# Gated cross-attention followed by a top-two mixture-of-experts feed-forward layer

A Trainium2 kernel in raw Bass, and a series of changes to it. Each change is traced through the code, then its result is given.

The kernel runs 32 batch entries through normalisation, cross-attention and a gated residual, then 16 row pairs of 512 rows through a routed feed-forward layer. Each engine has its own program, with a few steps unrolled, a register loop of two steps per trip, and an unrolled tail. Sync moves data, tensor does matmuls and transposes, scalar copies and exponentiates, vector does statistics, subtractions and reductions, and Pool does elementwise products and subtractions. Operands are split into a high and a low part so that three products usually stand for one. Order between engines comes from semaphores: `reach` waits for `per * index + n` on a counter, and `landed` waits for multiples of 16 on one of two load or store semaphores chosen by parity.

## The inputs

The reference program's inputs, by name, type and shape:

~~~text
x: float32 [32, 256, 256]
ctx_512: float32 [32, 77, 128]
g_xattn: float32 [1]
g_ffn: float32 [1]
L0_xattn_Wq: float32 [256, 256]
L0_xattn_bq: float32 [256]
L0_xattn_Wk: float32 [128, 256]
L0_xattn_bk: float32 [256]
L0_xattn_Wv: float32 [128, 256]
L0_xattn_bv: float32 [256]
L0_xattn_Wo: float32 [256, 256]
L0_xattn_bo: float32 [256]
L0_ffn_router: float32 [256, 8]
L0_ffn_experts_gate: float32 [8, 256, 128]
L0_ffn_experts_up: float32 [8, 256, 128]
L0_ffn_experts_down: float32 [8, 128, 256]
L0_ffn_shared_gate: float32 [256, 256]
L0_ffn_shared_up: float32 [256, 256]
L0_ffn_shared_down: float32 [256, 256]
~~~

## The kernel

This version passes the check below. Parts that the changes do not touch are left out, as marked.

~~~python
from contextlib import ExitStack
import concourse.bass as bass
from concourse import mybir
F32 = mybir.dt.float32
F32R = mybir.dt.float32r
U32 = mybir.dt.uint32
ALU = mybir.AluOpType
ACT = mybir.ActivationFunctionType
AX = mybir.AxisListType
P = 128
B, S, D = 32, 256, 256
LK, DC = 77, 128
HEADS, DK = 16, 16
NG, HPG = 4, 4
GW = HPG * LK
LE = LK + LK % 2
NB = -(-GW // P)
REST = GW - (NB - 1) * P
TPB = S // P
KD = D // P
E, DE, DS = 8, 128, 256
NCH = DS // P + E
NSH = DS // P
FW = NCH * P
PAIR = 2 * S
TPP = PAIR // P
NPAIR = B * S // PAIR
EPS = 1e-5
PEEL = 5
N_SMALL = 10
SCALE = DK ** -0.5
class Step:
    def __init__(self, k, off):
        self.k, self.off = k, off
    @property
    def index(self):
        return self.k * 2 + self.off
    @property
    def parity(self):
        return self.off % 2
    def plus(self, n):
        return Step(self.k, self.off + n)
    def count(self, per, n):
        return self.k * (2 * per) + (per * self.off + n)
def reach(eng, sem, step, per, n):
    if isinstance(step.k, int):
        if step.count(per, n) > 0:
            eng.wait_ge(sem, step.count(per, n))
    else:
        assert per * step.off + n > 0, "a register may hold zero"
        eng.wait_ge(sem, step.count(per, n))
def landed(eng, sems, step, n=1):
    value = step.k * (16 * n) + (step.off // 2 + 1) * (16 * n)
    if isinstance(step.k, int):
        if value > 0:
            eng.wait_ge(sems[step.parity], value)
    else:
        assert step.off // 2 + 1 > 0, "a register may hold zero"
        eng.wait_ge(sems[step.parity], value)
def f32(ap):
    return ap.bitcast(F32)
def build(nc, x, ctx_in, g_xattn, g_ffn, Wq, bq, Wk, bk, Wv, bv, Wo, bo, router,
          e_gate, e_up, e_down, s_gate, s_up, s_down, ident_in, mask_in, iota_in, out):
    with ExitStack() as ctx:
        def sb(name, shape, dt=F32):
            return ctx.enter_context(nc.sbuf_tensor(name, shape, dt))
        def sem(name):
            return ctx.enter_context(nc.semaphore(name))
# ... lines 69 to 78 left out
        eps = sb("eps", [P, TPP])
        gate = sb("gate", [P, 4])
        wq = sb("wq", [P, 2, KD, D], F32R)
        wk = sb("wk", [P, 2, NG, P], F32R)
# ... lines 83 to 87 left out
        wd = sb("wd", [P, 2, NCH, D], F32R)
        xin = sb("xin", [P, 2, TPB, D])
        cin = sb("cin", [LK, 2, DC])
        xres = sb("xres", [P, 2, TPB, D])
        xbias = sb("xbias", [P, TPB, D])
        x1b = sb("x1b", [P, 2, TPB, D])
        stats = sb("stats", [P, TPP, 6])
        mv = sb("mv", [P, TPP, 2])
        rstd = sb("rstd", [P, TPP])
        xh = sb("xh", [P, TPB, D])
        xT = sb("xT", [P, 2, KD, S], F32R)
        cT = sb("cT", [P, 2, 2, NB * P], F32R)
# ... lines 100 to 117 left out
        def over_pr(*dims):
            n = 1
            for d in dims:
                n *= d
            taken[0] += n
            flat = pr[:].rearrange("p a t g n -> p (a t g n)")[:, taken[0] - n:taken[0]]
            names = "abc"[:len(dims)]
            return flat.rearrange(f"p ({' '.join(names)}) -> p {' '.join(names)}", **dict(zip(names, dims))) \
                if len(dims) > 1 else flat
# ... lines 127 to 140 left out
        psS = ctx.enter_context(nc.psum_tensor("psS", [P, 4, 512], F32))
        psT = ctx.enter_context(nc.psum_tensor("psT", [P, 2, 512], F32))
        psM = ctx.enter_context(nc.psum_tensor("psM", [P, 2, 512], F32))
        x1_dram = nc.dram_tensor("x1_scratch", (B * S, D), F32, kind="Internal").ap()
# ... lines 145 to 149 left out
        a_st = [sem("a_st0"), sem("a_st1")]
        (a_stat, a_mv, a_eps, a_rstd, a_xh, a_xTp, a_xThi, a_xTlo, a_cTp, a_cThi, a_cTlo, a_q, a_qf, a_qhi,
         a_qlo, a_k, a_kt, a_kthi, a_ktlo, a_kbhi, a_kblo, a_s, a_mx, a_sub, a_exp, a_den, a_rden, a_pn,
         a_pTp, a_pThi, a_pTlo, a_o, a_otmp, a_of, a_ohi, a_olo, a_v, a_vm, a_vhi, a_vlo, a_wo,
         a_xb, a_x1) = [sem("a_" + n) for n in (
            "stat mv eps rstd xh xTp xThi xTlo cTp cThi cTlo q qf qhi qlo k kt kthi ktlo kbhi kblo s mx "
            "sub exp den rden pn pTp pThi pTlo o otmp of ohi olo v vm vhi vlo wo xb x1").split()]
        b_x = [sem("b_x0"), sem("b_x1")]
        b_st = [sem("b_st0"), sem("b_st1")]
        (b_stat, b_mv, b_eps, b_rstd, b_xh, b_xTp, b_xThi, b_xTlo, b_lgp, b_lgT, b_lgt, b_lg, b_top, b_topi,
         b_topf, b_sub, b_exp, b_sum, b_inv, b_hot, b_sel, b_cf, b_g, b_u, b_sil, b_h, b_hhi, b_hlo, b_y,
         b_acc) = [sem("b_" + n) for n in (
            "stat mv eps rstd xh xTp xThi xTlo lgp lgT lgt lg top topi topf sub exp sum inv hot sel cf "
            "g u sil h hhi hlo y acc").split()]
        block = ctx.enter_context(nc.Block())
        stage = [pr[:, i].rearrange("p t g n -> p (t g n)") for i in range(2)]
        rows = lambda w: w.rearrange("(k p) n -> p k n", p=P)
        one = lambda t, i: t[:, i].rearrange("p a b -> p (a b)") if len(t.shape) == 4 else t[:, i]
        jobs = [([(rows(Wq), 0, (KD, D))], lambda i: one(wq, i), KD * D),
                ([(Wk.rearrange("p (g n) -> p g n", g=NG), 64 * r, (NG, P, 64)) for r in range(2)],
                 lambda i: one(wk, i), NG * P),
# ... lines 171 to 173 left out
        for w_s, w_e, target in ((s_gate, e_gate, wg), (s_up, e_up, wu)):
            for k in range(KD):
                jobs.append(([(w_s[k * P:(k + 1) * P, :], 0, None),
                              (w_e[:, k * P:(k + 1) * P, :].rearrange("e p d -> p e d"), DS, (E, DE))],
                             lambda i, k=k, target=target: target[:, i, k, :], FW))
        for h in range(2):
            n0, n1 = (0, 5) if h == 0 else (5, NCH)
            parts = ([(rows(s_down), 0, (NSH, D))] if h == 0 else [])
            m0 = NSH if h == 0 else n0
            parts.append((e_down[m0 - NSH:n1 - NSH].rearrange("e p d -> p e d"), (m0 - n0) * D, (n1 - m0, D)))
            jobs.append((parts, lambda i, n0=n0, n1=n1: wd[:, i, n0:n1, :].rearrange("p a b -> p (a b)"),
                         (n1 - n0) * D))
        def staged(n):
            parts, target, width = jobs[n]
            v = stage[n % 2][:, 0:width]
            return v.rearrange("p (a b) -> p a b", a=KD) if n == 4 else v
        job_parts = [sum(len(j[0]) for j in jobs[n % 2:n + 1:2]) for n in range(len(jobs))]
        @block.sync
        def _(sp):
            def load_x(b):
                reach(sp, a_xh, b, 1, -1)
                reach(sp, a_cTp, b, 1, -1)
                sp.dma_start(xin[:, b.parity], x[b.index].rearrange("(t p) d -> p t d", p=P)
                             ).then_inc(a_x[b.parity], 16)
                sp.dma_start(cin[:, b.parity], ctx_in[b.index]).then_inc(a_x[b.parity], 16)
            def load_res(b):
                reach(sp, a_xb, b, 1, -1)
                sp.dma_start(xres[:, b.parity], x[b.index].rearrange("(t p) d -> p t d", p=P)
                             ).then_inc(a_res[b.parity], 16)
            def store_x1(b):
                reach(sp, a_x1, b, 1, 1)
                sp.dma_start(x1_dram[bass.ds(b.index * S, S), :].rearrange("(t p) d -> p t d", p=P),
                             x1b[:, b.parity]).then_inc(a_st[b.parity], 16)
            def load_x1(p):
                landed(sp, b_st, p.plus(-2))
                sp.dma_start(x1p[:, p.parity],
                             x1_dram[bass.ds(p.index * PAIR, PAIR), :].rearrange("(t p) d -> p t d", p=P)
                             ).then_inc(b_x[p.parity], 16)
            def store_out(p):
                reach(sp, b_acc, p, NCH - NSH + 1, NCH - NSH + 1)
                sp.dma_start(out[bass.ds(p.index * PAIR, PAIR), :].rearrange("(t p) d -> p t d", p=P),
                             x1p[:, p.parity]).then_inc(b_st[p.parity], 16)
            load_x(Step(0, 0))
            small = [(ident[:], ident_in), (mask[:], mask_in), (iota[:], iota_in),
# ... lines 218 to 223 left out
                     (bo_g[:], bo.rearrange("(a b) -> a b", a=1).partition_broadcast(P))]
            for dst, src in small:
                sp.dma_start(dst, src, allow_slow_non_contiguous=True).then_inc(w_in, 16)
            for n, (parts, target, width) in enumerate(jobs):
                if n >= 2:
                    sp.wait_ge(w_lo, n - 1)
                for src, at, dims in parts:
                    dst = stage[n % 2]
                    if dims is None:
                        dst = dst[:, at:at + src.shape[1]]
                    elif len(dims) == 2:
                        dst = dst[:, at:at + dims[0] * dims[1]].rearrange("p (a b) -> p a b", a=dims[0])
                    else:
                        dst = dst[:, 0:dims[0] * dims[1]].rearrange("p (a b) -> p a b", a=dims[0])[
                            :, :, at:at + dims[2]]
                    sp.dma_start(dst, src).then_inc(w_stage[n % 2], 16)
            load_x(Step(0, 1))
            def iteration(i):
                last = isinstance(i.k, int)
                if not last or i.off + 2 < B:
                    load_x(i.plus(2))
                if not last or 1 <= i.off <= B:
                    load_res(i.plus(-1))
                if not last or i.off >= 2:
                    store_x1(i.plus(-2))
            for i in range(PEEL):
                iteration(Step(0, i))
            with sp.Fori(0, (B - 3 - PEEL) // 2) as k:
                iteration(Step(k, PEEL))
                iteration(Step(k, PEEL + 1))
            for i in range(B - 3, B + 2):
                iteration(Step(0, i))
            landed(sp, a_st, Step(0, B - 2))
            landed(sp, a_st, Step(0, B - 1))
            load_x1(Step(0, 0))
            load_x1(Step(0, 1))
            store_out(Step(0, 0))
            with sp.Fori(0, (NPAIR - 2) // 2) as k:
                for off in (1, 2):
                    load_x1(Step(k, off + 1))
                    store_out(Step(k, off))
            store_out(Step(0, NPAIR - 1))
            landed(sp, b_st, Step(0, NPAIR - 2))
            landed(sp, b_st, Step(0, NPAIR - 1))
        @block.tensor
        def _(pe):
            mm = nc.tensor.matmul
            def scores(i):
                for s in range(4):
                    t, hh = s // 2, s % 2
                    if s == 0:
                        reach(pe, a_qhi, i, 1, 1)
                        reach(pe, a_qlo, i, 2, 2)
                        reach(pe, a_kbhi, i, 1, 1)
                        reach(pe, a_kblo, i, 1, 1)
                    reach(pe, a_sub, i, 4, s - 1)
                    for g2 in range(2):
                        g = 2 * hh + g2
                        for part in range(2):
                            last = mm(psS[:, 2 * (s % 2) + g2, 0:GW], qst[:, g, t * P:(t + 1) * P],
                                      kbd[:, part, g].rearrange("p k j -> p (k j)"),
                                      start=(part == 0), stop=(part == 1))
                    last.then_inc(a_s, 1)
            def out_proj(i):
                reach(pe, a_ohi, i, 1, 1)
                reach(pe, a_olo, i, 1, 1)
                reach(pe, a_pTlo, i, 6, 6)
                for t in range(TPB):
                    n = 0
                    for m in range(KD):
                        for a, w in ((0, 0), (0, 1), (1, 0)):
                            last = mm(psT[:, 1, t * D:(t + 1) * D], oT[:, a, m, t * P:(t + 1) * P],
                                      wo[:, w, m, :], start=(n == 0), stop=(n == 5))
                            n += 1
                last.then_inc(a_wo, 1)
            def front(b):
                reach(pe, a_xh, b, 1, 1)
                reach(pe, a_otmp, b, 1, -2)
                reach(pe, a_of, b, 1, -2)
                for k in range(KD):
                    for t in range(TPB):
                        last = nc.tensor.transpose(psM[:, 0, k * S + t * P:k * S + (t + 1) * P],
                                                   xh[:, t, k * P:(k + 1) * P], ident[:])
                last.then_inc(a_xTp, 1)
                landed(pe, a_x, b, 2)
                nc.tensor.transpose(psM[:, 1, 0:LK], cin[:, b.parity], ident[0:LK, 0:LK]).then_inc(a_cTp, 1)
                reach(pe, a_xThi, b, 1, 1)
                reach(pe, a_xTlo, b, 1, 1)
                for m in range(KD):
                    n = 0
                    for k in range(KD):
                        for w, a in ((0, 0), (1, 0), (0, 1)):
                            last = mm(psM[:, 0, m * S:(m + 1) * S], wq[:, w, k, m * P:(m + 1) * P],
                                      xT[:, a, k, :], start=(n == 0), stop=(n == 5))
                            n += 1
                last.then_inc(a_q, 1)
                reach(pe, a_cThi, b, 1, 1)
                reach(pe, a_cTlo, b, 1, 1)
                for g in range(NG):
                    for n, (w, a) in enumerate(((0, 0), (1, 0), (0, 1))):
                        last = mm(psM[:, 1, g * LE:(g + 1) * LE], wk[:, w, g, :], cT[:, b.parity, a, 0:LE * HPG:HPG],
                                  start=(n == 0), stop=(n == 2))
                last.then_inc(a_k, 1)
            def values(b):
                reach(pe, a_cThi, b, 1, 1)
                reach(pe, a_cTlo, b, 1, 1)
                reach(pe, a_pTlo, b.plus(-1), 6, 6)
                for blk in range(NB):
                    for n, (a, w) in enumerate(((0, 0), (0, 1), (1, 0))):
                        last = mm(psT[:, blk // 2, (blk % 2) * D:(blk % 2 + 1) * D],
                                  cT[:, b.parity, a, blk * P:(blk + 1) * P], wv[:, w, :], start=(n == 0), stop=(n == 2))
                last.then_inc(a_v, 1)
            def attend(b):
# ... lines 337 to 366 left out
                last.then_inc(a_o, 1)
            def iteration(i):
                last = isinstance(i.k, int)
                if not last or i.off < B:
                    scores(i)
                if not last or i.off >= 2:
                    out_proj(i.plus(-2))
                if not last or i.off + 1 < B:
                    front(i.plus(1))
                if not last or 1 <= i.off <= B:
                    nxt = i.plus(1) if (not last or i.off + 1 < B) else Step(0, B - 1)
                    reach(pe, a_qf, nxt, 1, 1)
                    reach(pe, a_kt, nxt, 1, 1)
                    attend(i.plus(-1))
                if not last or i.off < B:
                    values(i)
            pe.wait_ge(w_lo, 2)
            pe.wait_ge(w_hi, 2)
            pe.wait_ge(w_in, 16 * N_SMALL)
            pe.wait_ge(w_lo, len(jobs))
            pe.wait_ge(w_bias, 2)
            n = 0
            for m in range(KD):
                for a, w in ((0, 0), (0, 1), (1, 0)):
                    last = mm(psT[:, 0, 0:D], bv_b[:, a, m, :], wo[:, w, m, :], start=(n == 0), stop=(n == 5))
                    n += 1
            last.then_inc(w_bvwo, 1)
            front(Step(0, 0))
            for i in range(PEEL):
                iteration(Step(0, i))
            with pe.Fori(0, (B - 1 - PEEL) // 2) as k:
                iteration(Step(k, PEEL))
                iteration(Step(k, PEEL + 1))
            for i in range(B - 1, B + 2):
                iteration(Step(0, i))
            def transposes(p):
                reach(pe, b_xh, p, 1, 1)
                reach(pe, b_lg, p, 1, 0)
                for k in range(KD):
                    for t in range(TPP):
                        last = nc.tensor.transpose(psM[:, k, t * P:(t + 1) * P],
                                                   xh2[:, t, k * P:(k + 1) * P], ident[:])
                    last.then_inc(b_xTp, 1)
            def route(p):
                reach(pe, b_xThi, p, 2, 2)
                reach(pe, b_xTlo, p, 2, 2)
                n = 0
                for k in range(KD):
                    for w, a in ((0, 0), (1, 0), (0, 1)):
                        last = mm(psM[:, 0, :], wr[:, w, k, :], x2T[:, p.parity, a, k, :],
                                  start=(n == 0), stop=(n == 5))
                        n += 1
                last.then_inc(b_lgp, 1)
            def route_back(p):
                if isinstance(p.k, int):
                    reach(pe, b_lgT, p, 1, 1)
                for t in range(TPP):
                    last = nc.tensor.transpose(psM[:, 1, t * E:(t + 1) * E], lgT[:, t * P:(t + 1) * P],
                                               ident[0:E, 0:E])
                last.then_inc(b_lgt, 1)
# ... lines 427 to 473 left out
            pair(Step(0, 0), True, True)
            with pe.Fori(0, (NPAIR - 2) // 2) as k:
                pair(Step(k, 1), True, True)
                pair(Step(k, 2), True, True)
            pair(Step(0, NPAIR - 1), False, False)
        @block.scalar
        def _(act):
            act.wait_ge(w_in, 16 * N_SMALL)
            nc.scalar.activation(gains[:, 2:4], gains[:, 0:2], ACT.Tanh).then_inc(w_gain, 1)
            for n, (parts, target, width) in enumerate(jobs):
                act.wait_ge(w_stage[n % 2], 16 * job_parts[n])
                if n == 4:
                    act.wait_ge(w_zero, 1)
                nc.scalar.copy(target(0), staged(n)).then_inc(w_hi, 1)
            def front_x(b):
                reach(act, a_xTp, b, 1, 1)
                reach(act, a_q, b, 1, 0)
                nc.scalar.copy(xT[:, 0].rearrange("p a b -> p (a b)"), psM[:, 0, :]).then_inc(a_xThi, 1)
                reach(act, a_cTp, b, 1, 1)
                reach(act, a_v, b, 1, -1)
                nc.scalar.copy(cT[:, b.parity, 0, 0:GW].rearrange("p (k j) -> p k j", j=HPG),
                               psM[:, 1, 0:LK].unsqueeze(2).broadcast_to([P, LK, HPG])).then_inc(a_cThi, 1)
            def front_q(b):
                reach(act, a_q, b, 1, 1)
                reach(act, a_qlo, b, 2, 0)
                for m in range(KD):
                    last = nc.scalar.activation(qf[:, m, :], psM[:, 0, m * S:(m + 1) * S], ACT.Identity,
                                                bias=bq_c[:, m:m + 1])
                last.then_inc(a_qf, 1)
                reach(act, a_s, b, 4, 0)
                reach(act, a_qf, b, 1, 1)
                for r in range(2):
                    rs = slice(64 * r, 64 * r + 64)
                    last = nc.scalar.copy(qst[rs, r::2, :], qf[rs, :, :])
                last.then_inc(a_qhi, 1)
                reach(act, a_kt, b, 1, 1)
                reach(act, a_kbhi, b, 1, 0)
                nc.scalar.copy(kt2[:, 0], kt[:]).then_inc(a_kthi, 1)
                reach(act, a_ktlo, b, 1, 1)
                for j in range(HPG):
                    last = nc.scalar.activation(kbd[:, 1, :, :, j], f32(kt2[:, 1]), ACT.Copy,
                                                scale=mask[:, 0, j:j + 1])
                last.then_inc(a_kblo, 1)
            def exps(i, s):
                t, hh = s // 2, s % 2
                reach(act, a_sub, i, 4, s + 1)
                v = pr[:, i.parity, t, 2 * hh:2 * hh + 2, :]
                nc.scalar.activation(v, v, ACT.Exp, scale=SCALE).then_inc(a_exp, 1)
            def attend(b):
                for s in range(2 * NB):
                    t, blk = s // NB, s % NB
                    rs = slice(0, P if blk < NB - 1 else REST)
                    reach(act, a_pTp, b, 6, s + 1)
                    if s == 0:
                        reach(act, a_o, b, 1, 0)
                    nc.scalar.copy(pT[rs, 0, NG * blk:NG * (blk + 1), t * P:(t + 1) * P],
                                   psT[rs, s % 2, :].rearrange("p (g n) -> p g n", g=NG)).then_inc(a_pThi, 1)
                reach(act, a_o, b, 1, 1)
                reach(act, a_of, b, 1, 0)
                nc.scalar.copy(otmp[:], psM[64:P, :, :]).then_inc(a_otmp, 1)
            def attend_hi(b):
                reach(act, a_of, b, 1, 1)
                reach(act, a_wo, b, 1, 0)
                nc.scalar.copy(oT[:, 0], of[:]).then_inc(a_ohi, 1)
            def values(b):
                reach(act, a_vm, b, 1, 1)
                reach(act, a_o, b, 1, 0)
                nc.scalar.copy(vbd[:, :, 0, :], vm[:].rearrange("p a j d -> p a (j d)")).then_inc(a_vhi, 1)
            def iteration(i):
                last = isinstance(i.k, int)
                if not last or i.off < B:
                    for s in range(4):
                        exps(i, s)
                if not last or i.off + 1 < B:
                    front_x(i.plus(1))
                    front_q(i.plus(1))
                if not last or 1 <= i.off <= B:
                    attend(i.plus(-1))
                if not last or i.off < B:
                    values(i)
                if not last or 1 <= i.off <= B:
                    attend_hi(i.plus(-1))
            act.wait_ge(w_zero, 4)
            front_x(Step(0, 0))
            front_q(Step(0, 0))
            for i in range(PEEL):
                iteration(Step(0, i))
            with act.Fori(0, (B - 1 - PEEL) // 2) as k:
                iteration(Step(k, PEEL))
                iteration(Step(k, PEEL + 1))
            for i in range(B - 1, B + 2):
                iteration(Step(0, i))
            def hi(p):
                for k in range(KD):
                    reach(act, b_xTp, p, 2, k + 1)
                    nc.scalar.copy(x2T[:, p.parity, 0, k, :], psM[:, k, :]).then_inc(b_xThi, 1)
            def logits(p):
                reach(act, b_lgp, p, 1, 1)
                reach(act, b_lgt, p, 1, 0)
                nc.scalar.copy(lgT[:], psM[0:E, 0, :]).then_inc(b_lgT, 1)
            def exp(p):
                reach(act, b_sub, p, 1, 1)
                nc.scalar.activation(ex[:], ex[:], ACT.Exp).then_inc(b_exp, 1)
            def chunk(p, m):
                reach(act, b_g, p, NCH, m + 1)
                reach(act, b_h, p, NCH, m - 1)
                nc.scalar.activation(sil[m % 2], psS[:, 2 * (m % 2), :], ACT.Silu).then_inc(b_sil, 1)
                reach(act, b_h, p, NCH, m + 1)
                reach(act, b_y, p, NCH, m - 1)
                nc.scalar.copy(h2[:, m % 2, 0, :], hf[:, m % 2, :]).then_inc(b_hhi, 1)
            def pair(p, prep):
                for m in range(NCH):
                    chunk(p, m)
                    if prep and m == 4:
                        hi(p.plus(1))
                    if prep and m == 5:
                        logits(p.plus(1))
                    if prep and m == 7:
                        exp(p.plus(1))
# ... lines 593 to 595 left out
            pair(Step(0, 0), True)
            with act.Fori(0, (NPAIR - 2) // 2) as k:
                pair(Step(k, 1), True)
                pair(Step(k, 2), True)
            pair(Step(0, NPAIR - 1), False)
        @block.vector
        def _(dve):
            V = nc.vector
            V.memset(f32(wr[:]), 0.0).then_inc(w_zero, 1)
            V.memset(eps[:], EPS).then_inc(w_zero, 1)
            V.memset(half_neg[:], -0.5).then_inc(w_zero, 1)
            V.memset(f32(cT[:]), 0.0).then_inc(w_zero, 1)
            dve.wait_ge(w_in, 16 * N_SMALL)
            bv_cols = bv_c[:].unsqueeze(2).broadcast_to([P, KD, P])
            V.tensor_copy(bv_b[:, 0], bv_cols).then_inc(w_bias, 1)
            dve.wait_ge(w_bias, 1)
            V.tensor_tensor(bv_b[:, 1], bv_cols, f32(bv_b[:, 0]), ALU.subtract).then_inc(w_bias, 1)
            def stats_of(b, src, done):
                for t in range(TPB):
                    V.bn_stats(stats[:, t, :], src[:, t, :]).then_inc(a_stat, 1)
                reach(dve, a_stat, b, TPB, TPB)
                V.memset(gate[:, 0:1], 0.0)
                for t in range(TPB):
                    last = V.bn_aggr(mv[:, t, :], stats[:, t, :])
                last.then_inc(done, 1)
            def norm_stats(b):
                landed(dve, a_x, b, 2)
                stats_of(b, xin[:, b.parity], a_mv)
            def norm(b):
                reach(dve, a_rstd, b, 1, 1)
                reach(dve, a_mv, b, 1, 1)
                reach(dve, a_xTp, b, 1, 0)
                for t in range(TPB):
                    last = V.tensor_scalar(xh[:, t, :], xin[:, b.parity, t, :], mv[:, t, 0:1], rstd[:, t:t + 1],
                                           ALU.subtract, ALU.mult)
                last.then_inc(a_xh, 1)
            def split_weights():
                for n, (parts, target, width) in enumerate(jobs):
                    dve.wait_ge(w_hi, n + 1)
                    V.tensor_tensor(target(1), staged(n), f32(target(0)), ALU.subtract
                                    ).then_inc(w_lo, 1)
                dve.wait_ge(w_lo, len(jobs))
            def shift(i, s):
                t, hh = s // 2, s % 2
# ... lines 640 to 647 left out
                V.tensor_tensor(
                    pr[:, i.parity, t, 2 * hh:2 * hh + 2, :].rearrange("p g (k j) -> p g k j", j=HPG),
                    bank.rearrange("p g (k j) -> p g k j", j=HPG),
                    mx[:, s % 2, :].rearrange("p (g j) -> p g j", g=2).unsqueeze(2).broadcast_to([P, 2, LK, HPG]),
                    ALU.subtract).then_inc(a_sub, 1)
            def sums(i, t):
                reach(dve, a_exp, i, 4, 2 * t + 2)
                reach(dve, a_rden, i, 2, t - 1)
                V.tensor_reduce(den[:, t, :], pr[:, i.parity, t].rearrange("p g (k j) -> p g j k", j=HPG),
                                AX.X, ALU.add).then_inc(a_den, 1)
                reach(dve, a_den, i, 2, t + 1)
                reach(dve, a_pn, i, 2, t - 1)
                V.reciprocal(rden[:, t, :], den[:, t, :]).then_inc(a_rden, 1)
            def residual(i):
                reach(dve, a_wo, i, 1, 1)
                reach(dve, a_xb, i, 1, 1)
                landed(dve, a_st, i.plus(-2))
                V.scalar_tensor_tensor(x1b[:, i.parity].rearrange("p a b -> p (a b)"), psT[:, 1, :],
                                       gains[:, 2:3], xbias[:].rearrange("p a b -> p (a b)"),
                                       ALU.mult, ALU.add).then_inc(a_x1, 1)
            def front(b):
                reach(dve, a_xThi, b, 1, 1)
                V.tensor_tensor(xT[:, 1].rearrange("p a b -> p (a b)"), psM[:, 0, :],
                                f32(xT[:, 0]).rearrange("p a b -> p (a b)"), ALU.subtract).then_inc(a_xTlo, 1)
                reach(dve, a_cThi, b, 1, 1)
                V.tensor_tensor(cT[:, b.parity, 1, 0:GW].rearrange("p (k j) -> p k j", j=HPG),
                                psM[:, 1, 0:LK].unsqueeze(2).broadcast_to([P, LK, HPG]),
                                f32(cT[:, b.parity, 0, 0:GW]).rearrange("p (k j) -> p k j", j=HPG), ALU.subtract
                                ).then_inc(a_cTlo, 1)
                reach(dve, a_k, b, 1, 1)
                reach(dve, a_kthi, b, 1, 0)
                reach(dve, a_ktlo, b, 1, 0)
                V.tensor_tensor(kt[:], psM[:, 1, 0:NG * LE].rearrange("p (g k) -> p g k", g=NG)[:, :, 0:LK],
                                bk_c[:].unsqueeze(2).broadcast_to([P, NG, LK]), ALU.add).then_inc(a_kt, 1)
                reach(dve, a_kthi, b, 1, 1)
                reach(dve, a_kt, b, 1, 1)
                reach(dve, a_kblo, b, 1, 0)
                V.tensor_tensor(kt2[:, 1], kt[:], f32(kt2[:, 0]), ALU.subtract).then_inc(a_ktlo, 1)
            def attend(b):
                for s in range(2 * NB):
# ... lines 688 to 690 left out
                    V.tensor_tensor(pT[rs, 1, NG * blk:NG * (blk + 1), t * P:(t + 1) * P],
                                    psT[rs, s % 2, :].rearrange("p (g n) -> p g n", g=NG),
                                    f32(pT[rs, 0, NG * blk:NG * (blk + 1), t * P:(t + 1) * P]), ALU.subtract
                                    ).then_inc(a_pTlo, 1)
                reach(dve, a_otmp, b, 1, 1)
# ... lines 696 to 701 left out
            def values(b):
                reach(dve, a_v, b, 1, 1)
                reach(dve, a_vlo, b, 1, 0)
                V.tensor_tensor(vm[:], psT[:].rearrange("p a b -> p (a b)")[:, 0:NB * D].rearrange(
                                    "p (a j d) -> p a j d", j=HPG, d=DK),
                                mask[:, 1].unsqueeze(1).unsqueeze(3).broadcast_to([P, NB * NG, HPG, DK]), ALU.mult
                                ).then_inc(a_vm, 1)
            def iteration(i):
                last = isinstance(i.k, int)
                if not last or i.off + 1 < B:
                    norm_stats(i.plus(1))
                if not last or i.off < B:
                    for s in range(4):
                        shift(i, s)
                        if s == 1 and (not last or i.off + 1 < B):
                            norm(i.plus(1))
                    sums(i, 0)
                if not last or i.off >= 2:
                    residual(i.plus(-2))
                if not last or i.off < B:
                    sums(i, 1)
                if not last or i.off + 1 < B:
                    front(i.plus(1))
                if not last or 1 <= i.off <= B:
                    attend(i.plus(-1))
                if not last or i.off < B:
                    values(i)
            norm_stats(Step(0, 0))
            norm(Step(0, 0))
            split_weights()
            dve.wait_ge(w_zero, 4)
            dve.wait_ge(w_gain, 1)
            dve.wait_ge(w_bvwo, 1)
            V.tensor_tensor(bo_g[:], psT[:, 0, 0:D], bo_g[:], ALU.add).then_inc(w_bias, 1)
            dve.wait_ge(w_bias, 3)
            V.tensor_scalar(bo_g[:], bo_g[:], gains[:, 2:3], None, ALU.mult).then_inc(w_bias, 1)
            front(Step(0, 0))
            for i in range(PEEL):
                iteration(Step(0, i))
            with dve.Fori(0, (B - 1 - PEEL) // 2) as k:
                iteration(Step(k, PEEL))
                iteration(Step(k, PEEL + 1))
            for i in range(B - 1, B + 2):
                iteration(Step(0, i))
            def stats2(p):
                landed(dve, b_x, p)
                for t in range(TPP):
                    V.bn_stats(stats[:, t, :], x1p[:, p.parity, t, :]).then_inc(b_stat, 1)
                reach(dve, b_stat, p, TPP, TPP)
                V.memset(gate[:, 1:2], 0.0)
                for t in range(TPP):
                    last = V.bn_aggr(mv[:, t, :], stats[:, t, :])
                last.then_inc(b_mv, 1)
            def norm2(p):
                reach(dve, b_rstd, p, 1, 1)
                reach(dve, b_mv, p, 1, 1)
                reach(dve, b_xTp, p, 2, 0)
                for t in range(TPP):
                    last = V.tensor_scalar(xh2[:, t, :], x1p[:, p.parity, t, :], mv[:, t, 0:1], rstd[:, t:t + 1],
                                           ALU.subtract, ALU.mult)
                last.then_inc(b_xh, 1)
            def lo(p):
                for k in range(KD):
                    reach(dve, b_xThi, p, 2, k + 1)
                    V.tensor_tensor(x2T[:, p.parity, 1, k, :], psM[:, k, :], f32(x2T[:, p.parity, 0, k, :]),
                                    ALU.subtract).then_inc(b_xTlo, 1)
            def top2(p):
                reach(dve, b_lgt, p, 1, 1)
                V.tensor_copy(lg[:], psM[:, 1, 0:TPP * E].rearrange("p (t e) -> p t e", t=TPP)).then_inc(b_lg, 1)
                reach(dve, b_lg, p, 1, 1)
                V.memset(gate[:, 2:3], 0.0)
                for t in range(TPP):
                    last = V.max(top[:, t, :], lg[:, t, :])
                last.then_inc(b_top, 1)
                reach(dve, b_top, p, 1, 1)
                V.memset(gate[:, 3:4], 0.0)
                for t in range(TPP):
                    last = V.max_index(topi[:, t, :], top[:, t, :], lg[:, t, :])
                last.then_inc(b_topi, 1)
                V.tensor_tensor(ex[:], lg[:], top[:, :, 0:1].broadcast_to([P, TPP, E]), ALU.subtract
                                ).then_inc(b_sub, 1)
                reach(dve, b_topi, p, 1, 1)
# ... lines 784 to 804 left out
            def hidden(p, m):
                c = m % 2
                reach(dve, b_sil, p, NCH, m + 1)
                reach(dve, b_u, p, NCH, m + 1)
                reach(dve, b_hlo, p, NCH, m - 1)
                V.tensor_tensor(hf[:, c, :], psS[:, 2 * c + 1, :], sil[c], ALU.mult).then_inc(b_h, 1)
                reach(dve, b_hhi, p, NCH, m + 1)
                V.tensor_tensor(h2[:, c, 1, :], hf[:, c, :], f32(h2[:, c, 0, :]), ALU.subtract
                                ).then_inc(b_hlo, 1)
# ... lines 814 to 852 left out
            pair(Step(0, 0), True, True)
            with dve.Fori(0, (NPAIR - 2) // 2) as k:
                pair(Step(k, 1), True, True)
                pair(Step(k, 2), True, True)
            pair(Step(0, NPAIR - 1), False, False)
        @block.gpsimd
        def _(pool):
            G = nc.gpsimd
            def inv_std(step, n, mv_done, eps_done, rstd_done):
                reach(pool, mv_done, step, 1, 1)
                G.tensor_tensor(rstd[:, 0:n], mv[:, 0:n, 1], eps[:, 0:n], ALU.add).then_inc(eps_done, 1)
                reach(pool, eps_done, step, 1, 1)
                G.tensor_tensor(rstd[:, 0:n], rstd[:, 0:n], half_neg[:, 0:n], ALU.pow).then_inc(rstd_done, 1)
            def normalise(i, t):
                reach(pool, a_rden, i, 2, t + 1)
                for g2 in range(0, NG, 2):
                    v = pr[:, i.parity, t, g2:g2 + 2].rearrange("p g (k j) -> p g k j", j=HPG)
                    last = G.tensor_tensor(v, v, rden[:, t, HPG * g2:HPG * (g2 + 2)].rearrange("p (g j) -> p g j", g=2
                                           ).unsqueeze(2).broadcast_to([P, 2, LK, HPG]), ALU.mult)
                last.then_inc(a_pn, 1)
            def bias(b):
                landed(pool, a_res, b)
                reach(pool, a_x1, b, 1, 0)
                G.tensor_tensor(xbias[:], xres[:, b.parity], bo_g[:].unsqueeze(1).broadcast_to([P, TPB, D]),
                                ALU.add).then_inc(a_xb, 1)
            def front(b):
                reach(pool, a_qhi, b, 1, 1)
                reach(pool, a_s, b, 4, 0)
                reach(pool, a_pn, b, 2, 0)
                for r in range(2):
                    rs, ro = slice(64 * r, 64 * r + 64), slice(64 * (1 - r), 64 * (1 - r) + 64)
                    G.tensor_tensor(qst[ro, r::2, :], qf[rs, :, :], f32(qst[rs, r::2, :]), ALU.subtract
                                    ).then_inc(a_qlo, 1)
                    reach(pool, a_qlo, b, 2, r + 1)
                reach(pool, a_kthi, b, 1, 1)
                G.tensor_tensor(kbd[:, 0].rearrange("p g k j -> p (g k) j"),
                                f32(kt2[:, 0]).rearrange("p g k -> p (g k)").unsqueeze(2).broadcast_to([P, NG * LK, HPG]),
                                mask[:, 0].unsqueeze(1).broadcast_to([P, NG * LK, HPG]), ALU.mult
                                ).then_inc(a_kbhi, 1)
            def attend(b):
                reach(pool, a_ohi, b, 1, 1)
                G.tensor_tensor(oT[:, 1], of[:], f32(oT[:, 0]), ALU.subtract).then_inc(a_olo, 1)
            def values(b):
                reach(pool, a_vhi, b, 1, 1)
                G.tensor_tensor(vbd[:, :, 1, :], vm[:].rearrange("p a j d -> p a (j d)"), f32(vbd[:, :, 0, :]),
                                ALU.subtract).then_inc(a_vlo, 1)
            def iteration(i):
                last = isinstance(i.k, int)
                if not last or i.off + 1 < B:
                    inv_std(i.plus(1), TPB, a_mv, a_eps, a_rstd)
                if not last or i.off >= 2:
                    bias(i.plus(-2))
                if not last or i.off < B:
                    normalise(i, 0)
                    normalise(i, 1)
                if not last or i.off + 1 < B:
                    front(i.plus(1))
                if not last or i.off < B:
                    values(i)
                if not last or 1 <= i.off <= B:
                    attend(i.plus(-1))
            pool.wait_ge(w_zero, 3)
            inv_std(Step(0, 0), TPB, a_mv, a_eps, a_rstd)
            front(Step(0, 0))
            pool.wait_ge(w_bias, 4)
            for i in range(PEEL):
                iteration(Step(0, i))
            with pool.Fori(0, (B - 1 - PEEL) // 2) as k:
                iteration(Step(k, PEEL))
                iteration(Step(k, PEEL + 1))
            for i in range(B - 1, B + 2):
                iteration(Step(0, i))
            inv_std(Step(0, 0), TPP, b_mv, b_eps, b_rstd)
            inv_std(Step(0, 1), TPP, b_mv, b_eps, b_rstd)
            with pool.Fori(0, (NPAIR - 2) // 2) as k:
                inv_std(Step(k, 2), TPP, b_mv, b_eps, b_rstd)
                inv_std(Step(k, 3), TPP, b_mv, b_eps, b_rstd)
_INS = ['x', 'ctx_512', 'g_xattn', 'g_ffn', 'L0_xattn_Wq', 'L0_xattn_bq', 'L0_xattn_Wk', 'L0_xattn_bk',
        'L0_xattn_Wv', 'L0_xattn_bv', 'L0_xattn_Wo', 'L0_xattn_bo', 'L0_ffn_router', 'L0_ffn_experts_gate',
        'L0_ffn_experts_up', 'L0_ffn_experts_down', 'L0_ffn_shared_gate', 'L0_ffn_shared_up',
        'L0_ffn_shared_down']
def kernel(**inputs):
    import numpy as np
    import concourse.bacc as bacc
    from concourse.bass_utils import run_bass_kernel_spmd
    nc = bacc.Bacc("TRN2", target_bir_lowering=False, num_devices=1)
# ... lines 939 to 943 left out
    arrays["expert_numbers"] = np.tile(np.arange(E, dtype=np.float32), (P, 1))
    args = [nc.dram_tensor("in_" + n, a.shape, mybir.dt.from_np(a.dtype), kind="ExternalInput").ap()
            for n, a in arrays.items()]
    out = nc.dram_tensor("out", (B * S, D), F32, kind="ExternalOutput").ap()
# ... lines 948 to 951 left out
~~~

## The check

Each version is built for the chip and then run in the instruction-level simulator with its race detector on. The run must end, and the outputs must be finite and agree with the reference within bounds. A version can fail by a data race (a PSUM bank conflict among them), a semaphore race, a deadlock, NaN or inf, wrong values, a read of memory that it has not written, or a refusal by the build. The simulator fills memory that was never written with NaN and refuses most reads of bytes that still belong to an earlier tile.

## Change 1, to the kernel above

~~~diff
--- before.py
+++ after.py
@@ -187,7 +187,8 @@
             parts, target, width = jobs[n]
             v = stage[n % 2][:, 0:width]
             return v.rearrange("p (a b) -> p a b", a=KD) if n == 4 else v
-        job_parts = [sum(len(j[0]) for j in jobs[n % 2:n + 1:2]) for n in range(len(jobs))]
+        job_parts = [sum(len(j[0]) for j in jobs[:n + 1]) for n in range(len(jobs))]
+        N_SMALL = 11
         @block.sync
         def _(sp):
             def load_x(b):
@@ -236,7 +237,7 @@
                     else:
                         dst = dst[:, 0:dims[0] * dims[1]].rearrange("p (a b) -> p a b", a=dims[0])[
                             :, :, at:at + dims[2]]
-                    sp.dma_start(dst, src).then_inc(w_stage[n % 2], 16)
+                    sp.dma_start(dst, src).then_inc(w_in, 16)
             load_x(Step(0, 1))
             def iteration(i):
                 last = isinstance(i.k, int)
~~~

The change makes the weight loads increment `w_in` instead of `w_stage`, makes `job_parts` a running total over all jobs, and sets `N_SMALL` to 11 inside `build`. Two things are to be checked: whether each scalar-engine wait on `w_stage[n % 2]` for `16 * job_parts[n]` is met by some increment, and whether `w_in` at `16 * N_SMALL` implies that every small load has landed.

The weight-load line in the sync block now ends `.then_inc(w_in, 16)`, so the increment that fed `w_stage[n % 2]` is gone. The scalar engine's first job still waits for `16 * job_parts[0]`, which is 16. That wait has lost its producer and would hold back `w_hi`, then `w_lo`, then sync. It stands behind the scalar engine's own `w_in` wait, though, and vector's `w_in` wait does not depend on it, so these two `w_in` waits are met first.

The ten small loads add 160 to `w_in`. Job 0 has one part and job 1 has two, and sync issues all three before its first `w_lo` wait at `n == 2`. Thirteen transfers, worth 208, can be in flight while vector waits for `16 * 11 = 176`. The DMA page of the Trainium skill says that with a shared semaphore a later transfer's increments can fill an earlier one's count. Any eleven of the thirteen meet 176, so the wait may pass with two small loads outstanding: a semaphore race.

Verdict: it fails with a semaphore race.

Result: the version failed with a semaphore race.

~~~text
SemaphoreRace: DVE (I-3720) waits for semaphore $100 w_in >= 176, which can be met by SP (I-54) (incremented it to 16), SP (I-55) (incremented it to 32), SP (I-56) (incremented it to 48), SP (I-57) (incremented it to 64), SP (I-58) (incremented it to 80), SP (I-59) (incremented it to 96), SP (I-60) (incremented it to 112), SP (I-61) (incremented it to 128), SP (I-62) (incremented it to 144), SP (I-63) (incremented it to 160), SP (I-64) (incremented it to 176) and also by SP (I-56) (incremented it to 48), SP (I-57) (incremented it to 64), SP (I-58) (incremented it to 80), SP (I-59) (incremented it to 96), SP (I-60) (incremented it to 112), SP (I-61) (incremented it to 128), SP (I-62) (incremented it to 144), SP (I-63) (incremented it to 160), SP (I-64) (incremented it to 176), SP (I-65) (incremented it to 192), SP (I-66) (incremented it to 208): on hardware the wait may pass after either.
~~~

## Change 2, to the kernel above

~~~diff
--- before.py
+++ after.py
@@ -26,7 +26,6 @@
 TPP = PAIR // P
 NPAIR = B * S // PAIR
 EPS = 1e-5
-PEEL = 5
 N_SMALL = 10
 SCALE = DK ** -0.5
 class Step:
@@ -47,7 +46,7 @@
         if step.count(per, n) > 0:
             eng.wait_ge(sem, step.count(per, n))
     else:
-        assert per * step.off + n > 0, "a register may hold zero"
+        assert per * step.off + n >= 0
         eng.wait_ge(sem, step.count(per, n))
 def landed(eng, sems, step, n=1):
     value = step.k * (16 * n) + (step.off // 2 + 1) * (16 * n)
@@ -55,7 +54,7 @@
         if value > 0:
             eng.wait_ge(sems[step.parity], value)
     else:
-        assert step.off // 2 + 1 > 0, "a register may hold zero"
+        assert step.off // 2 + 1 >= 0
         eng.wait_ge(sems[step.parity], value)
 def f32(ap):
     return ap.bitcast(F32)
@@ -246,11 +245,11 @@
                     load_res(i.plus(-1))
                 if not last or i.off >= 2:
                     store_x1(i.plus(-2))
-            for i in range(PEEL):
+            for i in range(3):
                 iteration(Step(0, i))
-            with sp.Fori(0, (B - 3 - PEEL) // 2) as k:
-                iteration(Step(k, PEEL))
-                iteration(Step(k, PEEL + 1))
+            with sp.Fori(0, (B - 6) // 2) as k:
+                iteration(Step(k, 3))
+                iteration(Step(k, 4))
             for i in range(B - 3, B + 2):
                 iteration(Step(0, i))
             landed(sp, a_st, Step(0, B - 2))
@@ -273,7 +272,7 @@
                     t, hh = s // 2, s % 2
                     if s == 0:
                         reach(pe, a_qhi, i, 1, 1)
-                        reach(pe, a_qlo, i, 2, 2)
+                        reach(pe, a_qlo, i, 1, 1)
                         reach(pe, a_kbhi, i, 1, 1)
                         reach(pe, a_kblo, i, 1, 1)
                     reach(pe, a_sub, i, 4, s - 1)
@@ -392,11 +391,11 @@
                     n += 1
             last.then_inc(w_bvwo, 1)
             front(Step(0, 0))
-            for i in range(PEEL):
+            for i in range(3):
                 iteration(Step(0, i))
-            with pe.Fori(0, (B - 1 - PEEL) // 2) as k:
-                iteration(Step(k, PEEL))
-                iteration(Step(k, PEEL + 1))
+            with pe.Fori(0, (B - 4) // 2) as k:
+                iteration(Step(k, 3))
+                iteration(Step(k, 4))
             for i in range(B - 1, B + 2):
                 iteration(Step(0, i))
             def transposes(p):
@@ -495,7 +494,7 @@
                                psM[:, 1, 0:LK].unsqueeze(2).broadcast_to([P, LK, HPG])).then_inc(a_cThi, 1)
             def front_q(b):
                 reach(act, a_q, b, 1, 1)
-                reach(act, a_qlo, b, 2, 0)
+                reach(act, a_qlo, b, 1, 0)
                 for m in range(KD):
                     last = nc.scalar.activation(qf[:, m, :], psM[:, 0, m * S:(m + 1) * S], ACT.Identity,
                                                 bias=bq_c[:, m:m + 1])
@@ -556,11 +555,11 @@
             act.wait_ge(w_zero, 4)
             front_x(Step(0, 0))
             front_q(Step(0, 0))
-            for i in range(PEEL):
+            for i in range(3):
                 iteration(Step(0, i))
-            with act.Fori(0, (B - 1 - PEEL) // 2) as k:
-                iteration(Step(k, PEEL))
-                iteration(Step(k, PEEL + 1))
+            with act.Fori(0, (B - 4) // 2) as k:
+                iteration(Step(k, 3))
+                iteration(Step(k, 4))
             for i in range(B - 1, B + 2):
                 iteration(Step(0, i))
             def hi(p):
@@ -736,11 +735,11 @@
             dve.wait_ge(w_bias, 3)
             V.tensor_scalar(bo_g[:], bo_g[:], gains[:, 2:3], None, ALU.mult).then_inc(w_bias, 1)
             front(Step(0, 0))
-            for i in range(PEEL):
+            for i in range(3):
                 iteration(Step(0, i))
-            with dve.Fori(0, (B - 1 - PEEL) // 2) as k:
-                iteration(Step(k, PEEL))
-                iteration(Step(k, PEEL + 1))
+            with dve.Fori(0, (B - 4) // 2) as k:
+                iteration(Step(k, 3))
+                iteration(Step(k, 4))
             for i in range(B - 1, B + 2):
                 iteration(Step(0, i))
             def stats2(p):
@@ -878,12 +877,10 @@
             def front(b):
                 reach(pool, a_qhi, b, 1, 1)
                 reach(pool, a_s, b, 4, 0)
-                reach(pool, a_pn, b, 2, 0)
                 for r in range(2):
                     rs, ro = slice(64 * r, 64 * r + 64), slice(64 * (1 - r), 64 * (1 - r) + 64)
-                    G.tensor_tensor(qst[ro, r::2, :], qf[rs, :, :], f32(qst[rs, r::2, :]), ALU.subtract
-                                    ).then_inc(a_qlo, 1)
-                    reach(pool, a_qlo, b, 2, r + 1)
+                    last = G.tensor_tensor(qst[ro, r::2, :], qf[rs, :, :], f32(qst[rs, r::2, :]), ALU.subtract)
+                last.then_inc(a_qlo, 1)
                 reach(pool, a_kthi, b, 1, 1)
                 G.tensor_tensor(kbd[:, 0].rearrange("p g k j -> p (g k) j"),
                                 f32(kt2[:, 0]).rearrange("p g k -> p (g k)").unsqueeze(2).broadcast_to([P, NG * LK, HPG]),
@@ -915,11 +912,11 @@
             inv_std(Step(0, 0), TPB, a_mv, a_eps, a_rstd)
             front(Step(0, 0))
             pool.wait_ge(w_bias, 4)
-            for i in range(PEEL):
+            for i in range(3):
                 iteration(Step(0, i))
-            with pool.Fori(0, (B - 1 - PEEL) // 2) as k:
-                iteration(Step(k, PEEL))
-                iteration(Step(k, PEEL + 1))
+            with pool.Fori(0, (B - 4) // 2) as k:
+                iteration(Step(k, 3))
+                iteration(Step(k, 4))
             for i in range(B - 1, B + 2):
                 iteration(Step(0, i))
             inv_std(Step(0, 0), TPP, b_mv, b_eps, b_rstd)
~~~

The change peels three iterations, allows zero-valued register waits, counts `a_qlo` once per step, and drops Pool's waits on `a_pn` and between its `qst` subtractions. Two things are to be checked: whether one `a_qlo` increment on the last subtraction orders both for every user of `qst` and `qf`, and whether the `landed` wait on `a_st` in `residual` is valid at zero.

Pool's `front` issues the `r = 0` subtraction, then `r = 1`, and only the second adds to `a_qlo`. The GPSIMD page of the Trainium skill says that an instruction completes when all eight cores report, and that each core starts the next instruction after its own share. One count therefore covers both subtractions for `scores` and `front_q`.

In `residual`, `landed(dve, a_st, i.plus(-2))` is reached with `off = -1`, giving `16 * k`. On trip 0 that half of `x1b` has no earlier store, so zero is valid.

With `r = 1`, `ro` is 0:64 and `rs` is 64:128, so core 0 writes partitions 0-15 and reads 64-79. The `kbd` multiply covers 128 partitions, so core 4 reads 64-79. It waits only for `a_kthi`, which scalar posts without awaiting this step's subtractions. Core 4 can start while core 0 still reads, and two cores reading the same 16 partitions at once is unsafe. `front(Step(0, 0))` meets this; dropping `a_pn` exposes `normalise` likewise, from step 1.

Verdict: it fails with a data race.

Result: the version failed with a data race.

~~~text
RaceCondition: Serialization hazard (Pool instruction with Q7 core 0 reading SBUF partitions 64-79 then Pool instruction with Q7 core 4 reading SBUF partitions 64-79): the earlier instruction is Pool instruction #9 and engine Pool is only synchronized with Pool instructions through #7 when the current instruction issues; two Q7 cores both reading, or both writing, the same 16 SBUF partitions at the same time can corrupt data and hang the Pool engine (seen on trn2 hardware). Make the Pool engine wait for the earlier instruction's completion before it issues the current one.
Earlier instruction:
I-4707 :  PL TensorTensor out=[dt.float32r@qst_set+256:[[1024, 64], [512, 2], [1, 256]]] in=[dt.float32@qf_set+32768:[[512, 64], [1, 512]], dt.float32@qst_set+65792:[[1024, 64], [512, 2], [1, 256]]] op=AluOpType.subtract  update:S[a_qlo]++1
[cut]
~~~

## Change 3, to the kernel above

~~~diff
--- before.py
+++ after.py
@@ -26,7 +26,6 @@
 TPP = PAIR // P
 NPAIR = B * S // PAIR
 EPS = 1e-5
-PEEL = 5
 N_SMALL = 10
 SCALE = DK ** -0.5
 class Step:
@@ -47,7 +46,7 @@
         if step.count(per, n) > 0:
             eng.wait_ge(sem, step.count(per, n))
     else:
-        assert per * step.off + n > 0, "a register may hold zero"
+        assert per * step.off + n >= 0
         eng.wait_ge(sem, step.count(per, n))
 def landed(eng, sems, step, n=1):
     value = step.k * (16 * n) + (step.off // 2 + 1) * (16 * n)
@@ -55,7 +54,7 @@
         if value > 0:
             eng.wait_ge(sems[step.parity], value)
     else:
-        assert step.off // 2 + 1 > 0, "a register may hold zero"
+        assert step.off // 2 + 1 >= 0
         eng.wait_ge(sems[step.parity], value)
 def f32(ap):
     return ap.bitcast(F32)
@@ -246,11 +245,11 @@
                     load_res(i.plus(-1))
                 if not last or i.off >= 2:
                     store_x1(i.plus(-2))
-            for i in range(PEEL):
+            for i in range(3):
                 iteration(Step(0, i))
-            with sp.Fori(0, (B - 3 - PEEL) // 2) as k:
-                iteration(Step(k, PEEL))
-                iteration(Step(k, PEEL + 1))
+            with sp.Fori(0, (B - 6) // 2) as k:
+                iteration(Step(k, 3))
+                iteration(Step(k, 4))
             for i in range(B - 3, B + 2):
                 iteration(Step(0, i))
             landed(sp, a_st, Step(0, B - 2))
@@ -392,11 +391,11 @@
                     n += 1
             last.then_inc(w_bvwo, 1)
             front(Step(0, 0))
-            for i in range(PEEL):
+            for i in range(3):
                 iteration(Step(0, i))
-            with pe.Fori(0, (B - 1 - PEEL) // 2) as k:
-                iteration(Step(k, PEEL))
-                iteration(Step(k, PEEL + 1))
+            with pe.Fori(0, (B - 4) // 2) as k:
+                iteration(Step(k, 3))
+                iteration(Step(k, 4))
             for i in range(B - 1, B + 2):
                 iteration(Step(0, i))
             def transposes(p):
@@ -556,11 +555,11 @@
             act.wait_ge(w_zero, 4)
             front_x(Step(0, 0))
             front_q(Step(0, 0))
-            for i in range(PEEL):
+            for i in range(3):
                 iteration(Step(0, i))
-            with act.Fori(0, (B - 1 - PEEL) // 2) as k:
-                iteration(Step(k, PEEL))
-                iteration(Step(k, PEEL + 1))
+            with act.Fori(0, (B - 4) // 2) as k:
+                iteration(Step(k, 3))
+                iteration(Step(k, 4))
             for i in range(B - 1, B + 2):
                 iteration(Step(0, i))
             def hi(p):
@@ -613,9 +612,8 @@
             def stats_of(b, src, done):
                 for t in range(TPB):
                     V.bn_stats(stats[:, t, :], src[:, t, :]).then_inc(a_stat, 1)
-                reach(dve, a_stat, b, TPB, TPB)
-                V.memset(gate[:, 0:1], 0.0)
                 for t in range(TPB):
+                    reach(dve, a_stat, b, 2, t + 1)
                     last = V.bn_aggr(mv[:, t, :], stats[:, t, :])
                 last.then_inc(done, 1)
             def norm_stats(b):
@@ -729,27 +727,26 @@
             norm_stats(Step(0, 0))
             norm(Step(0, 0))
             split_weights()
-            dve.wait_ge(w_zero, 4)
+            dve.wait_ge(w_zero, 3)
             dve.wait_ge(w_gain, 1)
             dve.wait_ge(w_bvwo, 1)
             V.tensor_tensor(bo_g[:], psT[:, 0, 0:D], bo_g[:], ALU.add).then_inc(w_bias, 1)
             dve.wait_ge(w_bias, 3)
             V.tensor_scalar(bo_g[:], bo_g[:], gains[:, 2:3], None, ALU.mult).then_inc(w_bias, 1)
             front(Step(0, 0))
-            for i in range(PEEL):
+            for i in range(3):
                 iteration(Step(0, i))
-            with dve.Fori(0, (B - 1 - PEEL) // 2) as k:
-                iteration(Step(k, PEEL))
-                iteration(Step(k, PEEL + 1))
+            with dve.Fori(0, (B - 4) // 2) as k:
+                iteration(Step(k, 3))
+                iteration(Step(k, 4))
             for i in range(B - 1, B + 2):
                 iteration(Step(0, i))
             def stats2(p):
                 landed(dve, b_x, p)
                 for t in range(TPP):
                     V.bn_stats(stats[:, t, :], x1p[:, p.parity, t, :]).then_inc(b_stat, 1)
-                reach(dve, b_stat, p, TPP, TPP)
-                V.memset(gate[:, 1:2], 0.0)
                 for t in range(TPP):
+                    reach(dve, b_stat, p, TPP, t + 1)
                     last = V.bn_aggr(mv[:, t, :], stats[:, t, :])
                 last.then_inc(b_mv, 1)
             def norm2(p):
@@ -769,7 +766,6 @@
                 reach(dve, b_lgt, p, 1, 1)
                 V.tensor_copy(lg[:], psM[:, 1, 0:TPP * E].rearrange("p (t e) -> p t e", t=TPP)).then_inc(b_lg, 1)
                 reach(dve, b_lg, p, 1, 1)
-                V.memset(gate[:, 2:3], 0.0)
                 for t in range(TPP):
                     last = V.max(top[:, t, :], lg[:, t, :])
                 last.then_inc(b_top, 1)
@@ -915,11 +911,11 @@
             inv_std(Step(0, 0), TPB, a_mv, a_eps, a_rstd)
             front(Step(0, 0))
             pool.wait_ge(w_bias, 4)
-            for i in range(PEEL):
+            for i in range(3):
                 iteration(Step(0, i))
-            with pool.Fori(0, (B - 1 - PEEL) // 2) as k:
-                iteration(Step(k, PEEL))
-                iteration(Step(k, PEEL + 1))
+            with pool.Fori(0, (B - 4) // 2) as k:
+                iteration(Step(k, 3))
+                iteration(Step(k, 4))
             for i in range(B - 1, B + 2):
                 iteration(Step(0, i))
             inv_std(Step(0, 0), TPP, b_mv, b_eps, b_rstd)
~~~

The change peels three iterations, allows zero-valued register waits, removes three `gate` memsets, waits per tile before each `bn_aggr`, and lowers vector's later `w_zero` wait to 3. Two things are to be checked: whether the remaining waits order `stats` and `lg` writes before `bn_aggr` and `V.max` read them, and whether the `cT` memset is still ordered before vector's `front` writes `cT`.

`TPB` is 2 and each `V.bn_stats` adds one to `a_stat`, so tile `t` of step `b` brings it to `2 * b + t + 1`. That is the count `reach(dve, a_stat, b, 2, t + 1)` awaits before `bn_aggr` reads the tile. In `stats2`, `TPP` is 4 and the awaited count is `4 * p + t + 1`. `V.tensor_copy(lg[:], ...)` adds to `b_lg`, and vector waits for `p + 1` before `V.max`. Every reader waits on its own writer; the memsets wrote only `gate`.

The `cT` memset makes the fourth `w_zero` increment. Vector's `front` writes `cT` after `reach(dve, a_cThi, b, 1, 1)`, and scalar posts `a_cThi` in `front_x`, entered after `act.wait_ge(w_zero, 4)`. The memset has therefore completed.

The peel covers steps 0-2, 14 trips cover 3-30, and the tail covers 31-33; sync has 13 trips for 3-28, then 29-33. In `residual` the `a_st` wait of a trip's first step becomes `16 * k`, and on trip 0 that half of `x1b` has no store to await.

Verdict: it passes the check.

Result: the version passed the check.

## Change 4, on top of change 3

~~~diff
--- before.py
+++ after.py
@@ -272,7 +272,7 @@
                     t, hh = s // 2, s % 2
                     if s == 0:
                         reach(pe, a_qhi, i, 1, 1)
-                        reach(pe, a_qlo, i, 2, 2)
+                        reach(pe, a_qlo, i, 1, 1)
                         reach(pe, a_kbhi, i, 1, 1)
                         reach(pe, a_kblo, i, 1, 1)
                     reach(pe, a_sub, i, 4, s - 1)
@@ -494,7 +494,7 @@
                                psM[:, 1, 0:LK].unsqueeze(2).broadcast_to([P, LK, HPG])).then_inc(a_cThi, 1)
             def front_q(b):
                 reach(act, a_q, b, 1, 1)
-                reach(act, a_qlo, b, 2, 0)
+                reach(act, a_qlo, b, 1, 0)
                 for m in range(KD):
                     last = nc.scalar.activation(qf[:, m, :], psM[:, 0, m * S:(m + 1) * S], ACT.Identity,
                                                 bias=bq_c[:, m:m + 1])
@@ -612,8 +612,9 @@
             def stats_of(b, src, done):
                 for t in range(TPB):
                     V.bn_stats(stats[:, t, :], src[:, t, :]).then_inc(a_stat, 1)
+                reach(dve, a_stat, b, TPB, TPB)
+                V.memset(gate[:, 0:1], 0.0)
                 for t in range(TPB):
-                    reach(dve, a_stat, b, 2, t + 1)
                     last = V.bn_aggr(mv[:, t, :], stats[:, t, :])
                 last.then_inc(done, 1)
             def norm_stats(b):
@@ -727,7 +728,7 @@
             norm_stats(Step(0, 0))
             norm(Step(0, 0))
             split_weights()
-            dve.wait_ge(w_zero, 3)
+            dve.wait_ge(w_zero, 4)
             dve.wait_ge(w_gain, 1)
             dve.wait_ge(w_bvwo, 1)
             V.tensor_tensor(bo_g[:], psT[:, 0, 0:D], bo_g[:], ALU.add).then_inc(w_bias, 1)
@@ -745,8 +746,9 @@
                 landed(dve, b_x, p)
                 for t in range(TPP):
                     V.bn_stats(stats[:, t, :], x1p[:, p.parity, t, :]).then_inc(b_stat, 1)
+                reach(dve, b_stat, p, TPP, TPP)
+                V.memset(gate[:, 1:2], 0.0)
                 for t in range(TPP):
-                    reach(dve, b_stat, p, TPP, t + 1)
                     last = V.bn_aggr(mv[:, t, :], stats[:, t, :])
                 last.then_inc(b_mv, 1)
             def norm2(p):
@@ -766,6 +768,7 @@
                 reach(dve, b_lgt, p, 1, 1)
                 V.tensor_copy(lg[:], psM[:, 1, 0:TPP * E].rearrange("p (t e) -> p t e", t=TPP)).then_inc(b_lg, 1)
                 reach(dve, b_lg, p, 1, 1)
+                V.memset(gate[:, 2:3], 0.0)
                 for t in range(TPP):
                     last = V.max(top[:, t, :], lg[:, t, :])
                 last.then_inc(b_top, 1)
~~~

The change restores the `gate` memsets, grouped statistics waits and `w_zero` count, and makes `scores` and `front_q` wait for one `a_qlo` count per step while Pool still adds two. Two things are to be checked: whether `scores` reads `qst` only after both subtractions of its step, and whether `front_q` overwrites `qf` only after Pool has finished reading the previous step's values.

Pool's `front` adds one to `a_qlo` per subtraction, so step `i` ends at `2 * i + 2`, while `scores` waits for `i + 1`. At step 0 the first subtraction alone meets that. `scores` also executes `reach(pe, a_kbhi, i, 1, 1)`. Pool issues the `kbd` multiply that posts `a_kbhi` only after `reach(pool, a_qlo, b, 2, r + 1)` has passed with `r = 1`. Both subtractions have therefore written `qst`.

`front_q` of step `b` waits for `b` on `a_qlo`, though `2 * b` marks the end of Pool's reads for step `b - 1`. It first waits for `a_q` at `b + 1`, posted in the tensor engine's `front(b)`, behind `scores(b - 1)`. The TensorE page of the Trainium skill says that matmuls start and complete in program order, and those scores had awaited `a_kbhi` at `b`. Pool's reads of `qf` are over.

The restored memsets write `gate` columns 0, 1 and 2, one per call; `norm` awaits `a_mv`, `norm2` awaits `b_mv`, and `top2` awaits `b_top` afterwards.

Verdict: it passes the check.

Result: the version passed the check.

## Change 5, on top of change 4

~~~diff
--- before.py
+++ after.py
@@ -272,7 +272,7 @@
                     t, hh = s // 2, s % 2
                     if s == 0:
                         reach(pe, a_qhi, i, 1, 1)
-                        reach(pe, a_qlo, i, 1, 1)
+                        reach(pe, a_qlo, i, 2, 2)
                         reach(pe, a_kbhi, i, 1, 1)
                         reach(pe, a_kblo, i, 1, 1)
                     reach(pe, a_sub, i, 4, s - 1)
@@ -612,9 +612,9 @@
             def stats_of(b, src, done):
                 for t in range(TPB):
                     V.bn_stats(stats[:, t, :], src[:, t, :]).then_inc(a_stat, 1)
-                reach(dve, a_stat, b, TPB, TPB)
-                V.memset(gate[:, 0:1], 0.0)
                 for t in range(TPB):
+                    reach(dve, a_stat, b, 2, t + 1)
+                    V.memset(gate[:], 0.0)
                     last = V.bn_aggr(mv[:, t, :], stats[:, t, :])
                 last.then_inc(done, 1)
             def norm_stats(b):
~~~

The change restores the `a_qlo` wait of `scores` to two counts per step, and in `stats_of` moves the wait and a memset of all of `gate` into the per-tile loop. Two things are to be checked: whether `front_q`, still waiting for one `a_qlo` count per step, overwrites `qf` only after Pool's reads, and whether each `bn_aggr` is ordered after the `bn_stats` it reads.

Pool adds two to `a_qlo` per step. `front_q` of step `b` waits for only `b`, but before that for `a_q` at `b + 1`. The tensor engine posts that in `front(b)`, placed after `scores(b - 1)`, whose wait is again `2 * b` on `a_qlo`, the count after both of Pool's reads of the previous `qf`. Matmuls start in program order, so `qf` is overwritten only after those reads.

Each `V.bn_stats` adds one to `a_stat`, and tile `t` waits for `2 * b + t + 1`, so each `bn_aggr` follows the `bn_stats` it reads.

The memset between them is not covered. In `norm_stats(Step(0, 0))` vector issues two `bn_stats`, a memset of `gate[:]`, `bn_aggr`, a wait for `a_stat` at 2, and a second memset of `gate[:]`. The count of 2 comes from the second `bn_stats`, issued before the first memset, and that memset posts nothing. Issue order proves no completion, so two writes of the same bytes are unordered: a data race. Both store 0.0, so a chip would hold the same bytes either way.

Verdict: it fails with a data race.

Result: the version failed with a data race.

~~~text
RaceCondition: Single-core race (core 0)
WRITE(gate) without proper synchronization with prior op WRITE(gate) which is DVE instruction #9, but this WRITE is only synchronized with DVE instructions through #8.
Prior Instruction I-3301 : DVE Memset wait:S[a_stat]>=1 out=[dt.float32@gate_set:[[4, 128], [1, 4]]] mode=Const constant=0 
Current Instruction I-3304 : DVE Memset wait:S[a_stat]>=2 out=[dt.float32@gate_set:[[4, 128], [1, 4]]] mode=Const constant=0 
~~~

## Change 6, on top of change 3

~~~diff
--- before.py
+++ after.py
@@ -612,8 +612,9 @@
             def stats_of(b, src, done):
                 for t in range(TPB):
                     V.bn_stats(stats[:, t, :], src[:, t, :]).then_inc(a_stat, 1)
+                reach(dve, a_stat, b, TPB, TPB)
+                V.memset(gate[:, 0:1], 0.0)
                 for t in range(TPB):
-                    reach(dve, a_stat, b, 2, t + 1)
                     last = V.bn_aggr(mv[:, t, :], stats[:, t, :])
                 last.then_inc(done, 1)
             def norm_stats(b):
@@ -727,7 +728,7 @@
             norm_stats(Step(0, 0))
             norm(Step(0, 0))
             split_weights()
-            dve.wait_ge(w_zero, 3)
+            dve.wait_ge(w_zero, 4)
             dve.wait_ge(w_gain, 1)
             dve.wait_ge(w_bvwo, 1)
             V.tensor_tensor(bo_g[:], psT[:, 0, 0:D], bo_g[:], ALU.add).then_inc(w_bias, 1)
@@ -747,6 +748,7 @@
                     V.bn_stats(stats[:, t, :], x1p[:, p.parity, t, :]).then_inc(b_stat, 1)
                 for t in range(TPP):
                     reach(dve, b_stat, p, TPP, t + 1)
+                    V.memset(gate[:], 0.0)
                     last = V.bn_aggr(mv[:, t, :], stats[:, t, :])
                 last.then_inc(b_mv, 1)
             def norm2(p):
@@ -766,6 +768,7 @@
                 reach(dve, b_lgt, p, 1, 1)
                 V.tensor_copy(lg[:], psM[:, 1, 0:TPP * E].rearrange("p (t e) -> p t e", t=TPP)).then_inc(b_lg, 1)
                 reach(dve, b_lg, p, 1, 1)
+                V.memset(gate[:, 2:3], 0.0)
                 for t in range(TPP):
                     last = V.max(top[:, t, :], lg[:, t, :])
                 last.then_inc(b_top, 1)
~~~

The change restores the grouped wait and memset in `stats_of`, the `w_zero` count and the `top2` memset, and adds a memset of all of `gate` before each `bn_aggr` in `stats2`. Two things are to be checked: whether `b_stat` at `t + 1` guarantees the `stats` tile that `bn_aggr` reads, and whether the full-width `gate` memsets conflict with no other access to `gate`.

`TPP` is 4, and each `V.bn_stats` in `stats2` adds one to `b_stat`. Tile `t` of pair `p` brings the count to `4 * p + t + 1`, which is what `reach(dve, b_stat, p, TPP, t + 1)` awaits. Each `bn_aggr` therefore reads a finished `stats` tile.

`gate` has four columns, and `V.memset(gate[:], 0.0)` now writes all of them four times per pair, inside the tile loop. On the first pair vector issues `bn_stats` for tiles 0 to 3, then the memset for tile 0 behind `b_stat` at 1, `bn_aggr`, and the memset for tile 1 behind `b_stat` at 2. The count of 2 is posted by the `bn_stats` of tile 1, which vector issued before the first memset.

The first memset carries no increment, and neither does the `bn_aggr` after it. The second memset thus knows vector's work to be complete only through the `bn_stats` of tile 1, and issue order alone proves nothing more. The two overlapping writes of `gate` are unordered, a data race under the detector's rule. Both write 0.0, so on a chip the bytes would not differ.

Verdict: it fails with a data race.

Result: the version failed with a data race.

~~~text
RaceCondition: Single-core race (core 0)
WRITE(gate) without proper synchronization with prior op WRITE(gate) which is DVE instruction #1080, but this WRITE is only synchronized with DVE instructions through #1077.
Prior Instruction I-3901 : DVE Memset wait:S[b_stat]>=1 out=[dt.float32@gate_set:[[4, 128], [1, 4]]] mode=Const constant=0 
Current Instruction I-3904 : DVE Memset wait:S[b_stat]>=2 out=[dt.float32@gate_set:[[4, 128], [1, 4]]] mode=Const constant=0 
~~~

## Change 7, to the kernel above

~~~diff
--- before.py
+++ after.py
@@ -556,11 +556,11 @@
             act.wait_ge(w_zero, 4)
             front_x(Step(0, 0))
             front_q(Step(0, 0))
-            for i in range(PEEL):
+            for i in range(3):
                 iteration(Step(0, i))
-            with act.Fori(0, (B - 1 - PEEL) // 2) as k:
-                iteration(Step(k, PEEL))
-                iteration(Step(k, PEEL + 1))
+            with act.Fori(0, (B - 4) // 2) as k:
+                iteration(Step(k, 3))
+                iteration(Step(k, 4))
             for i in range(B - 1, B + 2):
                 iteration(Step(0, i))
             def hi(p):
@@ -613,9 +613,9 @@
             def stats_of(b, src, done):
                 for t in range(TPB):
                     V.bn_stats(stats[:, t, :], src[:, t, :]).then_inc(a_stat, 1)
-                reach(dve, a_stat, b, TPB, TPB)
-                V.memset(gate[:, 0:1], 0.0)
                 for t in range(TPB):
+                    reach(dve, a_stat, b, 2, t + 1)
+                    V.memset(gate[:], 0.0)
                     last = V.bn_aggr(mv[:, t, :], stats[:, t, :])
                 last.then_inc(done, 1)
             def norm_stats(b):
~~~

The change peels three iterations instead of `PEEL` on the scalar engine alone, and in `stats_of` puts a per-tile `a_stat` wait and a full `gate` memset before each `bn_aggr`. Two things are to be checked: whether the scalar loop covers the same steps with every `reach` count positive and matched to its producers, and whether each `bn_aggr` follows completion of its `bn_stats`.

The scalar engine now runs steps 0-2, then `(32 - 4) // 2 = 14` trips over steps 3-30, then 31-33, so all 34 iterations remain. A count depends only on `per * (2 * k + off) + n`, and parity on `off % 2`, so each step waits for the same values as its producers post. In the loop `front_x` has `off` 4 or more and waits for `a_v` at 3 or more; `attend` and `attend_hi` have `off` 2 or more and wait for `a_o` and `a_wo` at 2 or more. The assertion on positive counts holds for these.

In `stats_of` tile `t` waits for `2 * b + t + 1` on `a_stat`, which the `bn_stats` of that tile posts, so `bn_aggr` reads finished statistics.

`V.memset(gate[:], 0.0)` now runs for both tiles. At step 0 the second memset waits for `a_stat` at 2, posted by a `bn_stats` issued before the first memset. The first memset posts nothing, so its completion is unproven and the two writes of `gate` race. Both store 0.0, so a chip's bytes would be unharmed.

Verdict: it fails with a data race.

Result: the version failed with a data race.

~~~text
RaceCondition: Single-core race (core 0)
WRITE(gate) without proper synchronization with prior op WRITE(gate) which is DVE instruction #9, but this WRITE is only synchronized with DVE instructions through #8.
Prior Instruction I-3623 : DVE Memset wait:S[a_stat]>=1 out=[dt.float32@gate_set:[[4, 128], [1, 4]]] mode=Const constant=0 
Current Instruction I-3626 : DVE Memset wait:S[a_stat]>=2 out=[dt.float32@gate_set:[[4, 128], [1, 4]]] mode=Const constant=0 
~~~
